# A change to a kernel

A Trainium2 kernel in raw Bass. Each change is traced through the code before it is run; then its result is given, and at the end why.

## The inputs

From the reference program:

~~~python
kernel_name = 'mk_seq_postln_d1_jaxref_r4_3b8f8a'
~~~

The reference program's inputs, by name, type and shape:

~~~text
L0_attn_hidden_states: float32 [8, 512, 512]
L0_attn_in_proj_w: float32 [2048, 512]
L0_attn_conv_w: float32 [1024, 4]
L0_attn_conv_b: float32 [1024]
L0_attn_x_proj_w: float32 [64, 1024]
L0_attn_dt_proj_w: float32 [1024, 32]
L0_attn_dt_proj_b: float32 [1024]
L0_attn_A_log: float32 [1024, 16]
L0_attn_D: float32 [1024]
L0_attn_out_proj_w: float32 [512, 1024]
L0_ffn_gate_w: float32 [8, 512]
L0_ffn_expert_w: float32 [8, 512, 512]
L0_ffn_expert_b: float32 [8, 512]
~~~

## The kernel

This version passes the check below. Parts that the changes do not touch are left out, as marked.

~~~python
from contextlib import ExitStack
import concourse.bass as bass
from concourse import mybir
ALU = mybir.AluOpType
ACT = mybir.ActivationFunctionType
F32 = mybir.dt.float32
U32 = mybir.dt.uint32
I32 = mybir.dt.int32
AX = mybir.AxisListType
P = 128
NB = 8
L = 512
DM = 512
DI = 2 * DM
NS = 16
RANK = DM // 16
TAPS = 4
NE = 8
TOP = 2
KD = DM // P
ND = DI // P
NT = L // P
KX = RANK + 2 * NS
HALF = DI // DM
# ... lines 25 to 29 left out
BANKS = 2
AHEAD = 2
# ... lines 32 to 38 stand in the diff
PAIR = NT // 2
HL = L // 2
# ... lines 41 to 44 left out
ENGINES = ("sp", "pe", "act", "pool", "dve")
def each(name, n):
# ... lines 47 to 66 stand in the diff
    t, e = LAST_DEN[x[1]]
    of_tile = [i for i, (u, _) in enumerate(LAST_DEN) if u == t and i < x[1]]
# ... lines 69 to 72 left out
def tasks(x, alone):
    name, k = x[0], x[-1] if len(x) > 1 else 0
    t = k // HALF if name in ("yT", "gy", "sz") else None
    mm, turn = 0.88, 0.6
    ev = "dve" if alone else "act"
# ... lines 78 to 86 stand in the diff
        "storeE": [("sp", 0.5, [(("ln2", k), "act", 0.1)])],
        "next_z": [("sp", 0.5, [(("yT", HALF * NT - 1), "pe", 0.1), (("row", 60 + 12 * k), "dve", 0)])],
        "next_res": [("sp", 0.5, [(("bias", k), "sp", 2.5)])],
        "gather0": [("pool", 1.6, [(("fin", k), "sp", 4), (("finE", k), "sp", 4)])],
# ... lines 91 to 97 stand in the diff
        "sz": [("sp", 0.5, [(("gy", k - 2), "pool", 0.1)])],
        "gy": [] if alone else [("pool", 1.4, [(("sz", k), "sp", 5), (("szE", k // HALF), "act", 6), (("row", 2 * (t + 1) if t is not None else 0), "dve", 0.1)])],
        "yT": [("pe", turn, [(("gy", k), "pool", 0.1), (("out", k // 2 - 2), "pe", 0)] + [(("moeL", LAST_LATE), "pe", 0)] * alone), ("act", 0.6, [(x, "pe", 0.1)])],
# ... lines 101 to 112 stand in the diff
        "scatter": [("pool", 1.1, [(("scale", k), "act", 0.1), (("place",), "dve", 0.1)])],
        "load_E": [("sp", 2.5, [(("place",), "dve", 0.1), (("x", KD - 1), "pe", 0.1), (("x", ND - 1), "pe", 0.1), (("moeL", TILES - 1), "pe", 0.1)])],
# ... lines 115 to 119 left out
        "gyF": [("pool", 1.4, [(("row", 132 + 4 * (k // HALF)), "dve", 0.1), (("next_z", NT - 1), "sp", 4)])],
        "yTF": [("pe", turn, [(("gyF", k), "pool", 0.1), (("outF", k // HALF - 1), "pe", 0), (("moeL", TILES - 1), "pe", 0)]), ("act", 0.6, [(x, "pe", 0.1)])],
# ... lines 122 to 134 stand in the diff
        "biasF": [("pe", mm, [(("wTF", 0), "act", 0.1)]), ("dve", 0.7, [(x, "pe", 0.1), (("scaleF", TOP * k + 1), "act", 0.1)])],
        "load_EF": [("sp", 1.0, [(("placeF",), "dve", 0.1), (("moe", TILES - 3 + k), "pe", 0.1)])],
# ... lines 137 to 155 left out
        "moeL": [("pe", mm, [(("xsL", k), "act", 0.1), (("row", 4), "dve", 0), (("moeL", k - 2), "sp", 7)] if name == "moeL" else []),
                 ("act", 0.6, [(x, "pe", 0.1), (("moeL", k - 2), "sp", 4)] if name == "moeL" else []), ("sp", 1.5, [(x, "act", 0.1)])],
# ... lines 158 to 183 stand in the diff
TICK = 0.1
RELU_V = 3
# ... lines 186 to 193 left out
def plan(pieces, steps, pace, weave=False):
    todo, done, rows = {e: [] for e in ENGINES}, {}, {e: [] for e in ENGINES}
    for x in pieces:
        for e, cost, after in tasks(x, not steps):
# ... lines 198 to 204 left out
    parts = part_rows(halved)
    part_number = {row: r for r, row in enumerate(parts)}
    every = {"sp": 8, "pool": 2} if halved else {"sp": 8}
    added, users, turns, current, tokens, now, moved = {}, [], [], None, 0.0, 0.0, 0.0
    def ended(x, e, delay=0):
        if x[0] == "row":
            return not steps or added.get(x[1], 1e9) + delay <= now
        return x[0] not in MAIN and (x, e) not in exists or done.get((x, e), 1e9) + delay <= now
    def main_ready(e):
# ... lines 214 to 227 left out
        if e == "act":
            return ended(("scan", r - 2), "dve") if r > 1 else True
# ... lines 230 to 236 stand in the diff
    def start_main(e):
        r = main[e]
# ... lines 239 to 252 left out
    def may_start(x):
        if x[0] in TURNED:
            if not steps:
# ... lines 256 to 262 stand in the diff
    while any(todo.values()) or current:
        for e in ENGINES:
            if free[e] > now + 1e-6:
                continue
            ready = steps and main_ready(e)
            if e == "dve" and ready and tokens > 0:
                ready = not any(all(ended(*p) for p in after) for _, _, after in todo["dve"])
            if e == "pe" and ready and not current:
                ready = not any(x[0] in TURNED and following[e, x[0]] == x[1] and may_start(x) and all(ended(*p) for p in after) for x, _, after in todo["pe"])
# ... lines 272 to 278 left out
            if e == "pe" and current and not ahead:
                x, cost, share = current
# ... lines 281 to 319 left out
    def __init__(self, pieces, pace, blocks, next_blocks, steps=STEPS):
        order, users, turns = plan(pieces, steps, pace, steps > STEPS)
        self.steps = steps
# ... lines 323 to 335 left out
        self.place = {x: (s, k) for s in range(SLOTS) for k, x in enumerate(self.blocks[s])}
        self.after = {x: (self.blocks[s] + next_blocks[s:s + 1])[k + 1:k + 2] for x, (s, k) in self.place.items()}
        self.rows = {engine: [[(x, share) if engine == "pe" else x for row, x, share in order[engine] if row == k] for k in range(steps or 1)] for engine in ENGINES}
# ... lines 339 to 351 left out
def named(pieces, *names):
    return [x for x in pieces if x[0] in names]
TOKENS = tokens(*range(LATE))
# ... lines 355 to 368 stand in the diff
          "hd": each("load_F", len(KEPT)), "hm": tokens(*range(TILES, LAST_LATE))}
def by_urgency(bonus):
# ... lines 371 to 373 left out
        for e, cost, after in tasks(x, False):
# ... lines 375 to 378 left out
    for key, (_, after) in work.items():
# ... lines 380 to 383 left out
    def tail(key):
# ... lines 385 to 391 left out
SEG_TWO = Segment(by_urgency({"py": 23045, "Zb": 42908, "m0": 424, "ld": -89903, "o0": 58638, "o1": -28239, "ln": -41367, "sc": 41547, "mb": -67317, "pd": -3340, "lx": 59578, "px": -51479, "ps": 88843, "m1": -38198, "Za": -3010, "m2": 23879, "m3": -35493, "mw": 11990, "pp": -55598, "sk": -122854}), 0.38, W_TWO + W_O + GAP + [experts(2, LATE)], [x[0] for x in W_L])
# ... lines 393 to 399 stand in the diff
                   + [x for t in range(NT) for x in (("fsum2", t), ("fsq2", t), ("fln2", t), ("fstore", t))] + [(name, t) for t in range(PAIR) for name in ("gatherF0", "gatherF1")] + END, 0, W_LAST, [], 0)
# ... lines 401 to 415 left out
class When:
# ... lines 417 to 420 left out
        self.tail, self.home, self.before = seg is SEG_LAST, self, before
        self.final = Final(self) if seg is SEG_EPI else None
    def rows(self, engine):
        for step in range(self.seg.steps or 1):
            yield step, self.seg.rows[engine][step]
    def bank(self, piece):
        k = self.seg.use[piece]
        return k % BANKS, self.bank_base + k // BANKS + 1
    def turn(self, piece):
        k = self.seg.turned[piece]
        if not self.seg.steps:
            return k % 2, 0, self.turned_base + (k + 1)
        return 1 - self.seg.part_at[self.seg.turned_at[piece]] % 2, self.seg.nth[piece] % 2, self.turned_base + (k + 1)
# ... lines 434 to 444 left out
        self.seg, self.home, self.tail = home.seg, home, True
        self.b, self.e, self.d, self.odd = NB, NB - 1, NB - 2, NB % 2
    def bank(self, piece):
        return self.home.bank((OF_HALF[piece[0]],) + piece[1:])
    def turn(self, piece):
        return self.home.turn((OF_HALF[piece[0]],) + piece[1:])
# ... lines 451 to 464 left out
def build(nc, hid, hidT, w_inT, conv_w, conv_b, w_xT, w_dtT, dt_b, A_log, D, w_outT, gateT, w_expT, exp_b, ident_c, before_c, ramp_c, out):
    with ExitStack() as ctx:
        def sb(name, shape, dt=F32):
            return ctx.enter_context(nc.sbuf_tensor(name, shape, dt))
        def sem(name):
            return ctx.enter_context(nc.semaphore(name))
# ... lines 471 to 474 left out
        gate = sb("gate", [P, KD, NE])
        ident = sb("ident", [P, P])
        before = sb("before", [P, P])
        ones = sb("ones", [P, P])
# ... lines 479 to 487 left out
        rows = sb("rows", [P, L])
        xdbl, wTs = rows[0:KX, :], rows[KX:P, :]
        side = [sb(f"side{s}", [P, L]) for s in range(2)]
# ... lines 491 to 497 left out
        Ct = [sb(f"Ct{s}", [P, NT, NS]) for s in range(2)]
# ... lines 499 to 512 left out
        hits = sb("hits", [P, NT, NE])
        gap = sb("gap", [P, NT])
        eg = sb("eg", [P, NT])
        den = sb("den", [P, NT])
# ... lines 517 to 520 left out
        over = sb("over", [P, NE, NT])
# ... lines 522 to 524 left out
        row = sb("row", [P, NT, NE])
        place = sb("place", [P, 2, NT, TOP], U32)
# ... lines 527 to 539 left out
        def third(w, j):
            if w.seg is SEG_FIRST:
                return (zs[0], zs[1], spare[1])[j % 3][:, :]
            return hT[:, 1 + j % 3, :]
# ... lines 544 to 551 left out
        def x1_turned(w, t):
            return y[w.odd][:, t, 0:DM] if w.tail else tokT[:, t, :]
# ... lines 554 to 575 left out
        hTp = [ctx.enter_context(nc.psum_tensor(f"hTp{s}", [P, DI], F32)) for s in range(2)]
        bank = [ctx.enter_context(nc.psum_tensor(f"bank{s}", [P, 512], F32)) for s in range(BANKS)]
        b_dram = nc.dram_tensor("b_scratch", (NB, NS, L), F32).ap()
# ... lines 579 to 610 left out
        b_stored = sem("b_stored")
# ... lines 612 to 624 left out
        turned_taken = sem("turned_taken")
# ... lines 626 to 643 left out
        hits_ready = sem("hits_ready")
# ... lines 645 to 658 left out
        def tok(t):
            return slice(t * P, (t + 1) * P)
# ... lines 661 to 701 left out
        def _(sync):
# ... lines 703 to 735 left out
            def piece(w, x):
# ... lines 737 to 896 left out
                elif name == "load_T":
# ... lines 898 to 900 left out
                    sync.wait_ge(scattered, w.e * (16 * TOP * NT) + 16 * TOP * NT)
# ... lines 902 to 904 left out
                elif name == "bias":
# ... lines 906 to 909 left out
                    sync.dma_start(x1_dram[w.e, tok(t), :], res[:, t, :]).then_inc(x1_stored[t], 16)
                elif name in ("moe", "moeL"):
# ... lines 912 to 922 left out
                    rows, stored, _ = results_of(w, k, w.e if name == "moe" else w.d)
                    sync.dma_start(results_dram(w.e if name == "moe" else w.d)[k * P:(k + 1) * P, :] if k < TILES else ys_half[(k - TILES) * P:(k - TILES + 1) * P, :], rows).then_inc(stored, 16)
            def period(w):
                for step, pieces in w.rows("sp"):
                    m, j = step // ND, step % ND
                    if w.seg.steps and not w.seg.halved and j == 0:
                        if not (w.seg is SEG_PRO and m == 0):
                            sync.wait_ge(dbu_done, w.b * (NS * ND) + m * ND)
                            sync.sem_inc(seen_sp, 1)
# ... lines 932 to 937 stand in the diff
                if w.seg is SEG_FIRST:
                    sync.wait_ge(b_stored, 16)
# ... lines 940 to 948 left out
        def _(pe):
            def accumulate(dst, lhs, rhs, n, share=None):
                for k in range(n) if share is None else (share,):
                    mm = nc.tensor.matmul(dst, lhs(k), rhs(k), start=(k == 0), stop=(k == n - 1))
                return mm
            def state_part(b, q, halved, first, turns):
# ... lines 955 to 962 left out
                if not (isinstance(turns, int) and turns == 0):
                    pe.wait_ge(turned_taken, turns)
                for j in range(ND):
                    mm = nc.tensor.transpose(hTp[q % 2][:, tok(j)], hst[n % 2][:, j, start:start + P], ident[:, :])
                mm.then_inc(hT_done, 1)
# ... lines 968 to 1004 left out
            def piece(w, x, share):
# ... lines 1006 to 1017 left out
                if block:
                    slot_w, loads = w.weights(block)
                    W = slot_of(w if loads is not None else w.before, slot_w)
# ... lines 1021 to 1033 left out
                elif name == "xproj":
# ... lines 1035 to 1041 left out
                    if w.seg is SEG_FIRST:
                        pe.wait_ge(x_ready, share + 1)
                    if w.seg is SEG_FIRST:
                        mm = accumulate(ps[0:KX, :], lambda k: w_x(True)[:, k, :], lambda k: u[1 - w.odd][:, k, :], ND, share)
                    else:
                        mm = accumulate(ps[:, :], w_x_wide, lambda k: u[1 - w.odd][:, k, :], ND, share)
                elif name == "Ct":
# ... lines 1049 to 1051 left out
                    for t in range(NT):
                        mm = nc.tensor.matmul(ps[:, t * NS:(t + 1) * NS], rows[:, tok(t)], ident[:, RANK + NS:KX], start=True, stop=True)
                elif name == "dt":
# ... lines 1055 to 1059 left out
                    mm = nc.tensor.matmul(ps[:, :], w_rows[:, j * P:(j + 1) * P], rows[:, :], start=True, stop=True)
                elif name in ("z", "zb"):
# ... lines 1062 to 1064 left out
                    mm = accumulate(ps[:, :], lambda k: hT[:, k, tok(t)], lambda k: W[:, k, :], KD, share)
                elif name == "out":
                    t = x[1]
                    if share == 0:
                        pe.wait_ge(turned_taken, w.turn(("yT", HALF * t + 1))[2])
                        for h in range(0 if w.tail else HALF):
                            slot_w, loads = w.weights(("Wo", h))
                            pe.wait_ge(w_loaded[slot_w], loads * 16)
# ... lines 1073 to 1081 stand in the diff
                    mm = accumulate(ps[:, t * NE:(t + 1) * NE], lambda k: x1_turned(w, t)[:, tok(k)], lambda k: gate[:, k, :], KD)
                elif name == "wT":
                    first, end_t, g = group_of(x)
                    pe.wait_ge(wt_ready, w.e + 1 + g)
                    for t in range(first, end_t):
                        mm = nc.tensor.matmul(ps[0:NE, tok(t)], wt[:, t, :], ident[:, :], start=True, stop=True)
                elif name == "bias":
                    t = x[1]
                    sy, vy = w.bank(("wT",)) if not w.tail else w.bank(("wT", 1)) if t >= PAIR else w.bank(("wT", 0))
# ... lines 1091 to 1102 stand in the diff
                        pe.wait_ge(turned_taken, w.turn(("xsT", k))[2])
                    mm = accumulate(ps[:, :], lambda i: tokT[:, k % NT, tok(i)], lambda i: W[:, i, :], KD, share)
                elif name == "den":
                    t = LAST_DEN[x[1]][0]
                    if share == 0:
                        pe.wait_ge(turned_taken, w.turn(("x1T", t))[2])
                    mm = accumulate(ps[:, :], lambda i: x1_turned(w, t)[:, tok(i)], lambda i: W[:, i, :], KD, share)
                elif name == "moeL":
                    k = x[1]
                    if share == 0:
                        pe.wait_ge(turned_taken, w.turn(("xsL", k))[2])
                    mm = accumulate(ps[:, :], lambda i: side[k % 2][:, tok(i)], lambda i: W[:, i, :], KD, share)
                if share == SHARES.get(name, 1) - 1 and not (name == "logits" and x[1] % PAIR < PAIR - 1):
                    mm.then_inc(bank_full[s], 1)
# ... lines 1117 to 1133 left out
        def _(act):
            for j in range(KD):
                act.dma_start(delta[0][:, 0:KD, tok(j)], block_src(("Wx", 0))[:, :, tok(j)]).then_inc(head_w[j], 16)
# ... lines 1137 to 1139 left out
            def row_total(base, t, rows):
                nc.scalar.activation(rows, rows, ACT.Copy, accum_out=total[:, base, t:t + 1]).then_inc(total_ready[base], 1)
            def row_squares(count, base, t, rows):
# ... lines 1143 to 1155 stand in the diff
                name = x[0]
                if name in FIRST_HALF:
# ... lines 1158 to 1165 left out
                if name in TURNED:
                    slot, half, count = w.turn(x)
                    ps = turned_slot(w, slot, half)
                    act.wait_ge(turned_full, count)
# ... lines 1170 to 1179 left out
                if name == "x":
                    j = x[1]
                    nc.scalar.activation(u[1 - w.odd][:, j, :], ps[:, :], ACT.Identity, bias=cb[:, j:j + 1], scale=cw[:, j, TAPS - 1:TAPS]).then_inc(tap0_done, 1)
                elif name == "sig":
                    j, base = x[1], w.p * (3 * ND) + 3 * x[1]
# ... lines 1185 to 1191 left out
                    nc.scalar.activation(a, u[1 - w.odd][:, j, :], ACT.Exp, scale=-1.0).then_inc(sig_step, 1)
                elif name == "sig2":
                    j, base = x[1], w.p * (3 * ND) + 3 * x[1]
# ... lines 1195 to 1200 stand in the diff
                    if not (isinstance(w.p, int) and w.p == 0):
                        act.wait_ge(b_stored, w.p * 16)
                    nc.scalar.activation(xdbl[:, :], ps[0:KX, :], ACT.Copy).then_inc(bank_taken[s], 1)
                elif name == "yinit":
                    j = x[1]
                    nc.scalar.activation(y[1 - w.odd][:, :, j * P:(j + 1) * P], ps.rearrange("p (t d) -> p t d", t=NT),
                                         ACT.Copy).then_inc(turned_taken, 1)
                elif name == "skip":
                    j = x[1]
                    act.wait_ge(x_ready, w.p * ND + ND)
                    if j > 1:
                        act.wait_ge(turned_full, w.turn(("yinit", j - 2))[2])
# ... lines 1213 to 1215 left out
                    nc.scalar.activation(side[j % 2][:, :], u[1 - w.odd][:, j, :], ACT.Copy, scale=dskip[:, j:j + 1]).then_inc(xd_ready, 1)
                elif name == "dt":
                    j, a = x[1], third(w, x[1])
                    if not (w.seg is SEG_FIRST and j < 3):
                        act.wait_ge(delta_ready, w.p * ND + (j - 2))
                    if j == 0 and w.seg in (SEG_TWO, SEG_FULL):
# ... lines 1222 to 1233 stand in the diff
                        if j == ND - EARLY:
                            act.wait_ge(negA_ready, 2)
                        early_decay(j - (ND - EARLY))
                elif name in ("z", "zb"):
# ... lines 1238 to 1244 left out
                            act.wait_ge(z_ready, b * (HALF * NT) + (i - 1))
                            act.wait_ge(z_stored[i % 2], b * (16 * NT))
# ... lines 1247 to 1258 stand in the diff
                    nc.scalar.activation(side[x[1] % 2][:, :], ps, ACT.Copy).then_inc(turned_taken, 1)
                elif name == "x1T":
                    nc.scalar.activation(x1_turned(w, x[1]), ps, ACT.Copy).then_inc(turned_taken, 1)
                elif name == "yT":
                    nc.scalar.activation(y_turned(w, x[1]), ps, ACT.Copy).then_inc(turned_taken, 1)
                elif name == "xsT":
                    nc.scalar.activation(tokT[:, x[1] % NT, :], ps, ACT.Copy).then_inc(turned_taken, 1)
                elif name == "sq1":
                    act.wait_ge(total_ready[0], w.e * NT + (x[1] + 1))
                    row_squares(w.e * NT + (x[1] + 1), 0, x[1], res[:, x[1], :])
                elif name == "sum1":
# ... lines 1270 to 1275 stand in the diff
                    act.wait_ge(gathered[x[1]], w.d * (16 * TOP) + 16 * TOP)
                    row_total(1, x[1], rows_of(w, x[1]))
# ... lines 1278 to 1283 stand in the diff
                    if x[1] < PAIR:
                        act.wait_ge(half_gathered[x[1]], 32)
# ... lines 1286 to 1288 left out
                    row_total(0, x[1], res[:, x[1], :])
                elif name == "fsq2":
# ... lines 1291 to 1296 stand in the diff
                    if i == 0:
                        act.wait_ge(mix_ready, w.e + 1)
                        act.wait_ge(x1_ready, w.e * NT + (PAIR if w.tail else NT))
                        act.wait_ge(gy_done, w.e * (HALF * NT) + HALF * (PAIR if w.tail else NT))
                        for k in range(2):
                            act.wait_ge(z_stored[k], (w.b + 2) * (16 * NT) if w.seg in (SEG_TWO, SEG_FULL) else NB * (16 * NT))
                    nc.scalar.activation(staging(w, i), res[:, i // TOP, :], ACT.Copy, scale=mix[:, i // TOP, i % TOP:i % TOP + 1]).then_inc(staged, 1)
# ... lines 1304 to 1307 left out
                elif name in ("moe", "moeL"):
                    rows, stored, count = results_of(w, x[1], w.e if name == "moe" else w.d)
                    if x[1] >= 2 or w.seg is SEG_EPI:
                        act.wait_ge(stored, count - 16)
# ... lines 1312 to 1314 left out
                    nc.scalar.activation(rows, ps[:, :], ACT.Copy).then_inc(bank_taken[s], 1)
                elif name == "szE":
# ... lines 1317 to 1323 left out
                    act.dma_start(early_z(t, 0, HALF), z_dram[w.e, tok(t), :].rearrange("p (k n) -> p k n", k=HALF)).then_inc(early_in[t], 16)
# ... lines 1325 to 1503 left out
        def _(dve):
# ... lines 1505 to 1521 left out
            ROUTE_STEPS = 2 * NT + 11
# ... lines 1523 to 1736 left out
~~~

## The check

Each version is built for the chip and then run in the instruction-level simulator with its race detector on. The run must end, and the outputs must be finite and agree with the reference within bounds. A version can fail by a data race, a semaphore race, a deadlock, NaN or inf, wrong values, a read of memory that it has not written, or a refusal by the build. The simulator fills memory that was never written with NaN and refuses most reads of bytes that still belong to an earlier tile.

## Change 1, to the kernel above

~~~diff
--- before.py
+++ after.py
@@ -32,7 +32,7 @@
 SLOTS = 17
 USES_BANK = ("z", "zb", "moeL", "den", "countF", "biasF", "out", "outF", "gate", "gateF", "wTF", "count", "wT", "bias", "moe", "x", "xproj", "Ct", "dt")
 TURNED = ("yT", "x1T", "xsT", "xsL", "yinit", "yTF", "x1TF")
-FIRST_HALF = {"gyF": "gy", "yTF": "yT", "outF": "out", "sumF": "sum1", "sqF": "sq1", "lnF": "ln1", "x1TF": "x1T", "logF": "logits", "gateF": "gate", "routeF": "route", "wTF": "wT", "countF": "count", "placeF": "place", "scaleF": "scale", "scatterF": "scatter", "biasF": "bias"}
+FIRST_HALF = {"gyF": "gy", "yTF": "yT", "outF": "out", "sumF": "sum1", "sqF": "sq1", "rsF": "rs1", "lnF": "ln1", "x1TF": "x1T", "logF": "logits", "gateF": "gate", "routeF": "route", "wTF": "wT", "countF": "count", "placeF": "place", "scaleF": "scale", "scatterF": "scatter", "biasF": "bias"}
 OF_HALF = {v: k for k, v in FIRST_HALF.items()}
 STEPS = NS * ND
 NH = NT
@@ -47,20 +47,20 @@
     return [(name, j) for j in range(n)]
 def per_tile(*names):
     return [(name, t) for t in range(NT) for name in names]
-END_EPI = [x for g in range(0, NT, 2) for name in ("finE", "gather0", "gather1", "sum2", "sq2", "ln2", "storeE") for x in ((name, g), (name, g + 1))]
-END = [x for g in range(0, NT, 2) for name in ("fin", "gather0", "gather1", "sum2", "sq2", "ln2", "store") for x in ((name, g), (name, g + 1))]
+END_EPI = [x for g in range(0, NT, 2) for name in ("finE", "gather0", "gather1", "sum2", "sq2", "rs2", "ln2", "storeE") for x in ((name, g), (name, g + 1))]
+END = [x for g in range(0, NT, 2) for name in ("fin", "gather0", "gather1", "sum2", "sq2", "rs2", "ln2", "store") for x in ((name, g), (name, g + 1))]
 MIX = [("load_Wo",)] + each("load_res", NT) + [x for t in range(NT) for x in (("sz", 2 * t), ("sz", 2 * t + 1), ("gy", 2 * t), ("gy", 2 * t + 1),
                                                                              ("yT", 2 * t), ("yT", 2 * t + 1), ("out", t))] \
-    + per_tile("sum1", "sq1", "ln1") + each("x1T", NT) + [("gate",), ("count",), ("place",), ("route",)] + each("scale", TOP * NT) + each("scatter", TOP * NT)
+    + per_tile("sum1", "sq1", "rs1", "ln1") + each("x1T", NT) + [("gate",), ("count",), ("place",), ("route",)] + each("scale", TOP * NT) + each("scatter", TOP * NT)
 def tokens(*tiles):
     return [x for k in tiles + (None,) * bool(tiles) for x in [("xsT", k)] * (k is not None) + [("moe", k - 1 if k is not None else tiles[-1])] * (k != tiles[0])]
 LATE = TILES - 4
 ROUTED = [("load_E",), ("load_T",), ("wT",)] + each("bias", NT) + [("load_E2",)]
 MOE, MOE_EARLY = ROUTED + tokens(*range(TILES)), ROUTED + tokens(*range(LATE))
 MOE_LATE = [({"xsT": "xsL", "moe": "moeL"}[x[0]], x[1]) for x in tokens(*range(LATE, TILES))]
-Z = [x for i in range(HALF * NT) for x in (("z", i), ("z2", i))]
-ZB = [x for i in range(HALF * NT) for x in (("zb", i), ("zb2", i))]
-PRO = [("load_hx",), ("load_Wx",)] + each("x", ND) + [x for j in range(ND) for x in (("sig", j), ("sig2", j))] + [("load_wx",), ("xproj",), ("Ct",)] + each("skip", ND) + each("yinit", ND) + [x for j in range(ND) for x in (("dt", j), ("dt2", j))]
+Z = [x for i in range(HALF * NT) for x in (("z", i), ("z1", i), ("z2", i), ("z3", i))]
+ZB = [x for i in range(HALF * NT) for x in (("zb", i), ("zb1", i), ("zb2", i), ("zb3", i))]
+PRO = [("load_hx",), ("load_Wx",)] + each("x", ND) + [x for j in range(ND) for x in (("sig", j), ("sig2", j), ("sig3", j))] + [("load_wx",), ("xproj",), ("Ct",)] + each("skip", ND) + each("yinit", ND) + [x for j in range(ND) for x in (("dt", j), ("dt1", j), ("dt2", j), ("dt3", j))]
 def den_tasks(x, mm):
     if x[0] != "den":
         return []
@@ -78,9 +78,9 @@
     def silu(name, before_pe, before_act):
         if x[0] != name:
             return []
-        own = [(x, "pe", 0.1), ((name + "2", k - 1), "act", 0), ((name, k - 2), "pool", 0.1), ((name, k - 2), "sp", 4)]
-        return [("pe", mm, before_pe + [((name + "2", k - 2), "act", 0), ((name, k - 3), "pool", 0)]), ("act", 1.25, own + before_act),
-                ("pool", 1.3, [((name + "2", k), "act", 0.1)]), ("sp", 0.5, [(x, "pool", 0.1)])]
+        own = [(x, "pe", 0.1), ((name + "3", k - 1), "act", 0), ((name, k - 2), "pool", 0.1), ((name, k - 2), "sp", 4)]
+        return [("pe", mm, before_pe + [((name + "3", k - 2), "act", 0), ((name, k - 3), "pool", 0)]), ("act", 0.63, own + before_act),
+                ("pool", 1.3, [((name + "3", k), "act", 0.1)]), ("sp", 0.5, [(x, "pool", 0.1)])]
     return {
         "fin": [("sp", 0.5, [(("gate", 1), "dve", 8), (("moeL", ALL_TILES - 2), "sp", 4), (("moeL", ALL_TILES - 1), "sp", 4)] if alone else [(("row", 4), "dve", 0)] + [(("moeL", k), "sp", 4) for k in (TILES - 2, TILES - 1)] if k < 2 else [(("store", k - 2), "sp", 3.5)])],
         "finE": [("sp", 0.5, [(("gy", HALF * NT - 1), "pool", 0.1), (("moeL", TILES - 2), "sp", 4), (("moeL", TILES - 1), "sp", 4)])],
@@ -91,7 +91,8 @@
         "gather1": [("pool", 1.6, [(("gather0", k), "pool", 4.5)])],
         "sum2": [("act", 0.75, [(("gather1", k), "pool", 4.5)])],
         "sq2": [("act", 1.0, [(("sum2", k), "act", 0.1)])],
-        "ln2": [("act", 1.5, [(("sq2", k), "act", 0.1)])],
+        "rs2": [("act", 0.95, [(("sq2", k), "act", 0.1)])],
+        "ln2": [("act", 0.85, [(("rs2", k), "act", 0.1)])],
         "store": [("sp", 0.5, [(("ln2", k), "act", 0.1)])],
         "load_Wo": [("sp", 1.0, [(("sz", 1), "sp", 0)] * (not alone))],
         "load_res": [("sp", 0.5, [(("sz", 1), "sp", 0)] * (not alone))],
@@ -101,12 +102,13 @@
         "out": [("pe", mm, [(("yT", 2 * k + 1), "act", 0.1), (("load_Wo",), "sp", 11), (("WoE",), "act", 8)]), ("dve", 0.7, [(x, "pe", 0.1), (("load_res", k), "sp", 6)])],
         "sum1": [("act", 0.7, [(("out", k), "dve", 0.1)])],
         "sq1": [("act", 1.0, [(("sum1", k), "act", 0.1)])],
-        "ln1": [("act", 1.5, [(("sq1", k), "act", 0.1)])],
+        "rs1": [("act", 0.95, [(("sq1", k), "act", 0.1)])],
+        "ln1": [("act", 0.85, [(("rs1", k), "act", 0.1)])],
         "x1T": [("pe", turn, [(("ln1", k), "act", 0.1), (("out", k // 2 + 2), "pe", 0)][:1 if alone else 2] if name == "x1T" else []), ("act", 0.6, [(x, "pe", 0.1)])],
         "logits": [("pe", 1.2, [(("x1T", k), "act", 0.1)])],
-        "gate": [("pe", 3.0, [(("x1T", t), "act", 0.1) for t in range(NT)])] * (not alone)
+        "gate": [("pe", 0.9, [(("x1T", t), "act", 0.1) for t in range(NT)])] * (not alone)
                 + [("dve", 2.6 - 0.8 * alone, [(x, "pe", 0.1), (("logits", PAIR * k + 1), "pe", 0.1)]), ("act", 0.3, [(x, "dve", 0.1)])],
-        "count": [("pe", 2.2, [(("gate",), "dve", 0.1)])],
+        "count": [("pe", 1.1, [(("gate",), "dve", 0.1)])],
         "place": [("dve", 1.8, [(("count",), "pe", 0.1)])],
         "route": [("dve", 1.2, [(("place",), "dve", 0), (("gate", k) if alone else ("gate",), "act", 0.1)])],
         "scale": [("act", 0.75, [(("route",), "dve", 0.1), (("store", NT - 1), "sp", 4) if alone else (("z", HALF * NT - 1), "sp", 4)])],
@@ -122,13 +124,14 @@
         "outF": [("pe", mm, [(("yTF", 2 * k + 1), "act", 0.1)]), ("dve", 0.7, [(x, "pe", 0.1), (("next_res", k), "sp", 6)])],
         "sumF": [("act", 0.7, [(("outF", k), "dve", 0.1)])],
         "sqF": [("act", 1.0, [(("sumF", k), "act", 0.1)])],
-        "lnF": [("act", 1.5, [(("sqF", k), "act", 0.1)])],
+        "rsF": [("act", 0.95, [(("sqF", k), "act", 0.1)])],
+        "lnF": [("act", 0.85, [(("rsF", k), "act", 0.1)])],
         "x1TF": [("pe", turn, [(("lnF", k), "act", 0.1)]), ("act", 0.6, [(x, "pe", 0.1)])],
         "logF": [("pe", 1.2, [(("x1TF", k), "act", 0.1)])],
         "gateF": [("dve", 1.8, [(("logF", 1), "pe", 0.1)]), ("act", 0.3, [(x, "dve", 0.1)])],
         "routeF": [("dve", 1.2, [(("gateF", 0), "act", 0.1), (("placeF",), "dve", 0)])],
         "wTF": [("pe", 0.7, [(("routeF", 0), "dve", 0.1)]), ("act", 0.6, [(x, "pe", 0.1)])],
-        "countF": [("pe", 1.2, [(("gateF", 0), "dve", 0.1)])],
+        "countF": [("pe", 0.6, [(("gateF", 0), "dve", 0.1)])],
         "placeF": [("dve", 1.8, [(("countF",), "pe", 0.1), (("sum2", NT - 1), "act", 0)])],
         "scaleF": [("act", 0.75, [(("routeF", 0), "dve", 0.1)])],
         "scatterF": [("pool", 1.1, [(("scaleF", k), "act", 0.1), (("placeF",), "dve", 0.1)])],
@@ -158,26 +161,33 @@
         "z": silu("z", [(("moeL", TILES - 2 + k // NT), "sp", 7), (("load_hx",), "sp", 6)] if name == "z" else [],
                   [(("moeL", TILES - 1), "act", 0), (("zb", HALF * NT - 2 + k), "pool", 0.1), (("zb", HALF * NT - 2 + k), "sp", 4)] if name == "z" and k < 2 else []),
         "zb": silu("zb", [], []),
-        "z2": [("act", 1.3, [(("z", k), "act", 0)])],
-        "zb2": [("act", 1.3, [(("zb", k), "act", 0)])],
+        "z1": [("act", 0.62, [(("z", k), "act", 0)])],
+        "z2": [("act", 0.65, [(("z1", k), "act", 0)])],
+        "z3": [("act", 0.65, [(("z2", k), "act", 0.1)])],
+        "zb1": [("act", 0.62, [(("zb", k), "act", 0)])],
+        "zb2": [("act", 0.65, [(("zb1", k), "act", 0)])],
+        "zb3": [("act", 0.65, [(("zb2", k), "act", 0.1)])],
         "load_hx": [("sp", 0.5, [(("sz", 1), "sp", 0), (("zb", HALF * NT - 1), "pe", 0.1)])],
         "next_Wx": [("sp", 0.5, [(("z", NT - 1 + NT * k), "pe", 0.1)])],
         "load_Wx": [("sp", 1.0, [(("out", NT - 1), "pe", 0.1)])],
         "x": [("pe", mm, [(("load_hx",), "sp", 7), (("load_Wx",), "sp", 13), (("next_Wx", k // KD), "sp", 8)]), ("act", 0.8, [(x, "pe", 0.1)]), ("dve", 2.3, [(x, "act", 0.1)])],
-        "sig": [("act", 0.65, [(("x", k), "dve", 0.1), (("sig2", k - 1), "act", 0), (("sig", k - 2), "pool", 0.1)] + [(("z", HALF * NT - 2 + k), "pool", 0.1)] * (k < 2) if name == "sig" else []), ("pool", 1.3, [(("sig2", k), "act", 0.1)])],
-        "sig2": [("act", 1.3, [(("sig", k), "act", 0)])],
+        "sig": [("act", 0.65, [(("x", k), "dve", 0.1), (("sig3", k - 1), "act", 0), (("sig", k - 2), "pool", 0.1)] + [(("z", HALF * NT - 2 + k), "pool", 0.1)] * (k < 2) if name == "sig" else []), ("pool", 1.3, [(("sig3", k), "act", 0.1)])],
+        "sig2": [("act", 0.65, [(("sig", k), "act", 0.1)])],
+        "sig3": [("act", 0.65, [(("sig2", k), "act", 0.1)])],
         "load_wx": [("sp", 0.5, [(("z", HALF * NT - 1), "pe", 0.1), (("x", ND - 1), "pe", 0.1)])],
-        "xproj": [("pe", mm, [(("sig", ND - 1), "pool", 0.1), (("load_wx",), "sp", 5)]), ("act", 0.6, [(x, "pe", 0.1), (("bias", NT - 1), "pe", 0.1)]), ("sp", 0.5, [(x, "act", 0.1)])],
+        "xproj": [("pe", mm, [(("sig", ND - 1), "pool", 0.1), (("load_wx",), "sp", 5), (("bias", NT - 1), "pe", 0)]), ("act", 0.6, [(x, "pe", 0.1), (("bias", NT - 1), "pe", 0.1)]), ("sp", 0.5, [(x, "act", 0.1)])],
         "Ct": [("pe", 0.5, [(("xproj",), "act", 0.1)]), ("dve", 0.3, [(x, "pe", 0.1)])],
-        "skip": [(ev, 0.75, [(("sig", ND - 1), "pool", 0.1), (("yinit", k - 2), "pe", 0.1), (("z", HALF * NT - 1), "act", 0.1)] if name == "skip" else [])],
+        "skip": [(ev, 0.75, [(("sig", ND - 1), "pool", 0.1), (("yinit", k - 2), "pe", 0.1), (("z1", HALF * NT - 1), "act", 0.1)] if name == "skip" else [])],
         "yinit": [("pe", turn, [(("skip", k), ev, 0.1)]), (ev, 0.6, [(x, "pe", 0.1), (("yT", HALF * NT - 1), "act", 0)])],
-        "dt": [("pe", mm, [(("xproj",), "act", 0.1), (("dt2", k - 2), "act", 0), (("dt", k - 3), "pool", 0)] if name == "dt" else []), ("act", 1.4, [(x, "pe", 0.1), (("dt2", k - 1), "act", 0), (("dt", k - 3), "pool", 0.1), (("out", NT - 1), "pe", 0.1)] if name == "dt" else []),
-               ("pool", 1.3 if alone else 2.6, [(("dt2", k), "act", 0.1), (("skip", k), ev, 0.1)])] + [("dve", 1.3, [(("dt2", k), "act", 0.1)])] * alone,
-        "dt2": [("act", 1.3, [(("dt", k), "act", 0)])],
+        "dt": [("pe", mm, [(("xproj",), "act", 0.1), (("dt3", k - 2), "act", 0), (("dt", k - 3), "pool", 0)] if name == "dt" else []), ("act", 0.7, [(x, "pe", 0.1), (("dt3", k - 1), "act", 0), (("dt", k - 3), "pool", 0.1), (("out", NT - 1), "pe", 0.1)] if name == "dt" else []),
+               ("pool", 1.3 if alone else 2.6, [(("dt3", k), "act", 0.1), (("skip", k), ev, 0.1)])] + [("dve", 1.3, [(("dt3", k), "act", 0.1)])] * alone,
+        "dt1": [("act", 0.7, [(("dt", k), "act", 0)])],
+        "dt2": [("act", 0.65, [(("dt1", k), "act", 0)])],
+        "dt3": [("act", 0.65, [(("dt2", k), "act", 0.1)])],
     }[name]
-SHARES = {"z": 4, "zb": 4, "x": 4, "out": 8, "moe": 4, "moeL": 4, "den": 4, "outF": 8, "xproj": 8}
+SHARES = {"z": 4, "zb": 4, "x": 4, "out": 8, "moe": 4, "moeL": 4, "den": 4, "outF": 8, "xproj": 8, "gate": 4, "count": 2, "countF": 2}
 RELEASE = {"x": ("x", "dve"), "out": ("out", "dve"), "gate": ("gate", "dve"), "count": ("place", "dve"), "bias": ("bias", "dve"), "den": ("den", "dve"), "countF": ("placeF", "dve"), "biasF": ("biasF", "dve"), "outF": ("outF", "dve"), "gateF": ("gateF", "dve"), "wTF": ("wTF", "act"), "Ct": ("Ct", "dve"),
-           "z": ("z", "act"), "zb": ("zb", "act"), "moeL": ("moeL", "act"), "wT": ("wT", "act"), "moe": ("moe", "act"), "xproj": ("xproj", "act"), "dt": ("dt", "act")}
+           "z": ("z1", "act"), "zb": ("zb1", "act"), "moeL": ("moeL", "act"), "wT": ("wT", "act"), "moe": ("moe", "act"), "xproj": ("xproj", "act"), "dt": ("dt1", "act")}
 MOVED = {"load_Wo": 8, "load_res": 1, "sz": 1, "load_hx": 4, "fin": 1, "store": 1, "finE": 1, "storeE": 1, "z": 1, "zb": 1, "next_Wx": 4, "load_Wx": 8, "load_E": 8, "load_E2": 4,
          "load_T": 2, "xsT": 1, "xsL": 1, "moe": 5, "moeL": 5, "bias": 1, "load_F": 4, "next_z": 2, "next_res": 1, "load_EF": 4, "load_TF": 2, "load_D": 3, "B": 1}
 MAIN = ("exp", "dbu", "B", "part", "scan")
@@ -230,7 +240,7 @@
         if e == "pool":
             return ended(("scan", r - 4), "dve") if r > 3 else True
         if e == "sp":
-            return r == 0 or ended(("dbu", 8 * r - 1), "pool", 0.1)
+            return r == 0 or ended(("dbu", 8 * r - 1), "pool", 0.1) and (r < steps // 8 - 1 or ended(("xproj",), "sp", 2.5))
         if e == "pe":
             return (parts[r] % ND or r == 0 or ended(("scan", parts[r] - 1), "dve", 0.15)) and (r < 2 or added.get(parts[r - 1], 1e9) + 0.1 <= now) and all(ended(x, "act", 0.1) for x in turns[-2:])
         return ended(("exp", r), "act", 0.1) and ended(("dbu", r), "pool", 0.1) and (r % 2 or r < 2 or ended(("part", r // 2 - 1), "pe", 0.15))
@@ -256,7 +266,7 @@
                 return len(turns) < 2 or ended(turns[-2], "dve" if turns[-2][0] == "yinit" else "act", 0.1)
             row = row_of("pe")
             here = [y for r, y, _ in rows["pe"] if r == row and y[0] in TURNED]
-            return added.get(row, 1e9) + 0.1 <= now and (len(here) < 2 or ended(here[-2], "act", 0.1))
+            return added.get(row, 1e9) + 0.1 <= now and (len(here) < 2 or row == parts[-1] and ended(here[-2], "act", 0.1))
         if x[0] in ("logits", "logF") and x[1] % PAIR:
             return True
         return len(users) < BANKS or ended((RELEASE[users[-BANKS][0]][0],) + users[-BANKS][1:], RELEASE[users[-BANKS][0]][1], 0.1)
@@ -355,14 +365,14 @@
 GROUPS = {"L0": MOE_LATE[:4], "L1": MOE_LATE[4:], "E0": END[:len(END) // 2], "E1": END[len(END) // 2:], "EE": END_EPI[:len(END) // 2], "EF": END_EPI[len(END) // 2:], "ld": named(MIX, "load_Wo", "load_res"),
           "o0": [x for x in MIX if x[0] in ("sz", "gy", "yT", "out") and x[1] < (2 if x[0] == "out" else 4)],
           "o1": [x for x in MIX if x[0] in ("sz", "gy", "yT", "out") and x[1] >= (2 if x[0] == "out" else 4)],
-          "ln": named(MIX, "sum1", "sq1", "ln1", "x1T", "gate", "count", "place", "route"), "sc": named(MIX, "scale", "scatter"), "Za": Z[:HALF * NT], "Zb": Z[HALF * NT:],
-          "lx": named(PRO, "load_hx", "load_wx") + each("next_Wx", HALF), "lW": named(PRO, "load_Wx"), "px": named(PRO, "x"), "ps": named(PRO, "sig", "sig2"),
-          "pp": named(PRO, "xproj", "Ct"), "sk": named(PRO, "skip"), "py": named(PRO, "yinit"), "pd": named(PRO, "dt", "dt2"),
+          "ln": named(MIX, "sum1", "sq1", "rs1", "ln1", "x1T", "gate", "count", "place", "route"), "sc": named(MIX, "scale", "scatter"), "Za": Z[:2 * HALF * NT], "Zb": Z[2 * HALF * NT:],
+          "lx": named(PRO, "load_hx", "load_wx") + each("next_Wx", HALF), "lW": named(PRO, "load_Wx"), "px": named(PRO, "x"), "ps": named(PRO, "sig", "sig2", "sig3"),
+          "pp": named(PRO, "xproj", "Ct"), "sk": named(PRO, "skip"), "py": named(PRO, "yinit"), "pd": named(PRO, "dt", "dt1", "dt2", "dt3"),
           "mb": named(ROUTED, "bias", "load_E2"), "mw": named(ROUTED, "load_E", "load_T", "wT"),
           "m0": TOKENS[:6], "m1": TOKENS[6:12], "m2": TOKENS[12:18], "m3": TOKENS[18:], "ZB": ZB, "Z": Z,
           "m4": tokens(*range(LATE, TILES)), "lz": [("szE", 0), ("szE", 1), ("WoE",), ("szE", 2), ("szE", 3)], "lr": named(MIX, "load_res"), "oe": [x for x in MIX if x[0] in ("gy", "yT", "out") and x[1] < (2 if x[0] == "out" else 4)], "of": [x for x in MIX if x[0] in ("gy", "yT", "out") and x[1] >= (2 if x[0] == "out" else 4)],
           "lb": named(PRO, "load_hx", "load_wx"), "nz": each("next_z", NT) + each("next_res", NT),
-          "h0": each("gyF", NT) + each("yTF", NT) + each("outF", PAIR), "h1": [(name, t) for t in range(PAIR) for name in ("sumF", "sqF", "lnF", "x1TF", "logF")] + [("gateF", 0), ("countF",), ("placeF",), ("routeF", 0)],
+          "h0": each("gyF", NT) + each("yTF", NT) + each("outF", PAIR), "h1": [(name, t) for t in range(PAIR) for name in ("sumF", "sqF", "rsF", "lnF", "x1TF", "logF")] + [("gateF", 0), ("countF",), ("placeF",), ("routeF", 0)],
           "h2": each("scaleF", TOP * PAIR) + each("scatterF", TOP * PAIR), "h3": [("wTF", 0)] + each("biasF", PAIR), "hl": [("load_TF",)] + each("load_EF", 3),
           "m5": tokens(*range(TILES))[:15], "m6": tokens(*range(TILES))[15:],
           "we": named(ROUTED, "load_E"), "wt": named(ROUTED, "load_T"), "ww": named(ROUTED, "wT"), "w2": named(ROUTED, "load_E2"), "bi": named(ROUTED, "bias"),
@@ -393,7 +403,7 @@
 SEG_FULL = Segment(by_urgency({"pp": -10390, "sk": -20915, "L0": 30876, "L1": -1699, "m0": -4874, "m1": -1377, "Zb": 8543, "py": -1361, "m2": -12569, "pd": -12545, "mb": -6204, "m3": 18895, "mw": -611, "ld": -12029, "o0": 5409, "o1": 12917, "ln": 9049, "sc": -52266, "lx": 10140, "px": 5525, "ps": -9849, "Za": -18093, "E0": -10085, "E1": -2724}), 1.13, W_FULL + W_O + GAP + [experts(2, LATE)], [x[0] for x in W_L])
 SEG_EPI = Segment(by_urgency({"lz": -14, "L0": -106, "lr": 72, "oe": 116, "of": -111, "ln": -46, "sc": 76, "wt": -52, "we": -117, "w2": -173, "ww": 150, "nz": -5, "bi": 72, "L1": 12, "EE": 77, "EF": 121, "h0": 49, "h1": 120, "h2": -40, "h3": 117, "hl": 146, "hd": 117, "m5": 126, "m6": -14, "hm": 119}), 2,
                   W_EPI + W_O + GAP + [experts(2, LAST_LATE), KEPT_IN[15], KEPT_IN[16]], [W_LATE[0][0], W_LATE[1][0]] + [None] * 12 + [W_LATE[2][0]], 2 * STEPS)
-LAST_ROWS = [x for t in range(PAIR, NT) for x in [("yT", HALF * t + h) for h in range(HALF)] + [("out", t), ("sum1", t), ("sq1", t), ("ln1", t), ("x1T", t), ("logits", t)]]
+LAST_ROWS = [x for t in range(PAIR, NT) for x in [("yT", HALF * t + h) for h in range(HALF)] + [("out", t), ("sum1", t), ("sq1", t), ("rs1", t), ("ln1", t), ("x1T", t), ("logits", t)]]
 SEG_LAST = Segment([("load_D", e) for e in GONE] + LAST_ROWS + [("gate", 1), ("route", 1), ("wT", 1)]
                    + [({"xsT": "xsL", "moe": "moeL"}[x[0]], x[1]) for x in tokens(*range(LAST_LATE, ALL_TILES))]
                    + [x for i in range(len(LAST_DEN)) for x in [("den", i)] + [("bias", t) for t in range(NT) if ("den", i) in last_den(t)]]
@@ -932,6 +942,7 @@
                         if m + 1 < w.seg.states:
                             load_B(w.b, m + 1)
                         else:
+                            sync.wait_ge(b_stored, w.p * 16 + 16)
                             load_B(w.p, 0)
                     for x in pieces:
                         piece(w, x)
@@ -1073,9 +1084,10 @@
                     mm = accumulate(ps[:, :], lambda k: y_turned(w, HALF * t + k // KD)[:, tok(k % KD)],
                                     lambda k: slot_of(w.home, 2 + k // KD)[:, k % KD, :], ND, share)
                 elif name == "gate":
-                    pe.wait_ge(turned_taken, w.turn(("x1T", NT - 1))[2])
-                    for t in range(NT):
-                        mm = accumulate(ps[:, t * NE:(t + 1) * NE], lambda k: x1_turned(w, t)[:, tok(k)], lambda k: gate[:, k, :], KD)
+                    if share == 0:
+                        pe.wait_ge(turned_taken, w.turn(("x1T", NT - 1))[2])
+                    t = share
+                    mm = accumulate(ps[:, t * NE:(t + 1) * NE], lambda k: x1_turned(w, t)[:, tok(k)], lambda k: gate[:, k, :], KD)
                 elif name == "logits":
                     t = x[1]
                     pe.wait_ge(turned_taken, w.turn(("x1T", t))[2])
@@ -1091,12 +1103,14 @@
                     pe.wait_ge(bank_taken[sy], vy)
                     mm = nc.tensor.matmul(ps[:, :], wTs[:, tok(t)], expb, start=True, stop=True)
                 elif name == "count":
-                    pe.wait_ge(hits_ready, w.e + 1 + w.tail)
-                    for t in range(NT):
-                        mm = nc.tensor.matmul(ps[:, NT * NE:(NT + 1) * NE], ones[:, :], hits[:, t, :], start=(t == 0), stop=(t == NT - 1))
-                    for i in range(NT):
-                        mm = nc.tensor.matmul(ps[:, i * NE:NT * NE], (ones if i else before)[:, :], hits[:, 0:NT - i, :],
-                                              start=(i == 0), stop=(i == NT - 1))
+                    if share == 0:
+                        pe.wait_ge(hits_ready, w.e + 1 + w.tail)
+                        for t in range(NT):
+                            mm = nc.tensor.matmul(ps[:, NT * NE:(NT + 1) * NE], ones[:, :], hits[:, t, :], start=(t == 0), stop=(t == NT - 1))
+                    else:
+                        for i in range(NT):
+                            mm = nc.tensor.matmul(ps[:, i * NE:NT * NE], (ones if i else before)[:, :], hits[:, 0:NT - i, :],
+                                                  start=(i == 0), stop=(i == NT - 1))
                 elif name == "moe":
                     k = x[1]
                     if share == 0:
@@ -1143,13 +1157,14 @@
                 nc.scalar.activation(less[:, base, t:t + 1], total[:, base, t:t + 1], ACT.Copy, scale=-1.0 / DM).then_inc(less_ready[base], 1)
                 act.wait_ge(less_ready[base], count)
                 nc.scalar.activation(unread[:, :], rows, ACT.Square, bias=less[:, base, t:t + 1], accum_out=squares[:, base, t:t + 1], saturate=False).then_inc(squares_ready[base], 1)
-            def normalize(count, base, t, rows, ready):
+            def row_spread(count, base, t):
                 act.wait_ge(squares_ready[base], count)
                 nc.scalar.activation(lnv[:, base, t:t + 1], squares[:, base, t:t + 1], ACT.Ln, bias=eps[:, 0:1], scale=1.0 / DM).then_inc(lnv_ready[base], 1)
                 act.wait_ge(lnv_ready[base], count)
                 nc.scalar.activation(rstd[:, base, t:t + 1], lnv[:, base, t:t + 1], ACT.Exp, scale=-0.5).then_inc(rstd_ready[base], 1)
                 act.wait_ge(rstd_ready[base], count)
                 nc.scalar.activation(shift[:, base, t:t + 1], less[:, base, t:t + 1], ACT.Copy, scale=rstd[:, base, t:t + 1]).then_inc(shift_ready[base], 1)
+            def normalize(count, base, t, rows, ready):
                 act.wait_ge(shift_ready[base], count)
                 nc.scalar.activation(rows, rows, ACT.Identity, bias=shift[:, base, t:t + 1], scale=rstd[:, base, t:t + 1]).then_inc(ready, 1)
             def piece(w, x):
@@ -1195,6 +1210,9 @@
                     a = side[j % 2][:, :]
                     act.wait_ge(sig_step, base + 1)
                     nc.scalar.activation(a, a, ACT.Ln, bias=1.0).then_inc(sig_step, 1)
+                elif name == "sig3":
+                    j, base = x[1], w.p * (3 * ND) + 3 * x[1]
+                    a = side[j % 2][:, :]
                     act.wait_ge(sig_step, base + 2)
                     nc.scalar.activation(a, a, ACT.Exp, scale=-1.0).then_inc(sig_step, 1)
                 elif name == "xproj":
@@ -1222,12 +1240,18 @@
                         so, vo = w.bank(("out", NT - 1))
                         act.wait_ge(bank_full[so], vo)
                     nc.scalar.activation(a, ps[:, :], ACT.Abs, bias=dtb[:, j:j + 1]).then_inc(sp_step, 1)
+                elif name == "dt1":
+                    j = x[1]
+                    s, v = w.bank(("dt", j))
+                    ps = bank[s]
                     if not (w.seg is SEG_FIRST and j >= RELU_V):
                         nc.scalar.activation(delta[1 - w.odd][:, j, :], ps[:, :], ACT.Relu, bias=dtb[:, j:j + 1]).then_inc(bank_taken[s], 1)
                 elif name == "dt2":
                     j, a = x[1], third(w, x[1])
                     act.wait_ge(sp_step, w.p * (2 * ND) + (2 * j + 1))
                     nc.scalar.activation(a, a, ACT.Exp, scale=-1.0).then_inc(sp_step, 1)
+                elif name == "dt3":
+                    j, a = x[1], third(w, x[1])
                     act.wait_ge(sp_step, w.p * (2 * ND) + (2 * j + 2))
                     nc.scalar.activation(a, a, ACT.Ln, bias=1.0).then_inc(sp_ready, 1)
                     if w.seg is SEG_FIRST and j >= ND - EARLY:
@@ -1247,12 +1271,18 @@
                     base = b * (3 * HALF * NT) + 3 * i
                     a = side[i % 2][:, :]
                     nc.scalar.activation(a, ps[:, :], ACT.Exp, scale=-1.0).then_inc(zsig_step, 1)
+                elif name in ("z1", "zb1"):
+                    i, (s, v) = x[1], w.bank((name[:-1], x[1]))
+                    ps = bank[s]
                     nc.scalar.activation(zs[i % 2][:, :], ps[:, :], ACT.Copy).then_inc(bank_taken[s], 1)
                 elif name in ("z2", "zb2"):
                     i, base = x[1], (w.p if name == "z2" else w.b) * (3 * HALF * NT) + 3 * x[1]
                     a = side[i % 2][:, :]
                     act.wait_ge(zsig_step, base + 1)
                     nc.scalar.activation(a, a, ACT.Ln, bias=1.0).then_inc(zsig_step, 1)
+                elif name in ("z3", "zb3"):
+                    i, base = x[1], (w.p if name == "z3" else w.b) * (3 * HALF * NT) + 3 * x[1]
+                    a = side[i % 2][:, :]
                     act.wait_ge(zsig_step, base + 2)
                     nc.scalar.activation(a, a, ACT.Exp, scale=-1.0).then_inc(zsig_step, 1)
                 elif name == "xsL":
@@ -1270,6 +1300,8 @@
                     s, v = w.bank(("out", x[1]))
                     act.wait_ge(bank_taken[s], v)
                     row_total(0, x[1], res[:, x[1], :])
+                elif name == "rs1":
+                    row_spread(w.e * NT + (x[1] + 1), 0, x[1])
                 elif name == "ln1":
                     normalize(w.e * NT + (x[1] + 1), 0, x[1], res[:, x[1], :], x1_ready)
                 elif name == "sum2":
@@ -1278,6 +1310,8 @@
                 elif name == "sq2":
                     act.wait_ge(total_ready[1], w.d * NT + (x[1] + 1))
                     row_squares(w.d * NT + (x[1] + 1), 1, x[1], rows_of(w, x[1]))
+                elif name == "rs2":
+                    row_spread(w.d * NT + (x[1] + 1), 1, x[1])
                 elif name == "ln2":
                     normalize(w.d * NT + (x[1] + 1), 1, x[1], rows_of(w, x[1]), out_ready)
                 elif name == "fsum2":
@@ -1291,6 +1325,7 @@
                     act.wait_ge(total_ready[0], w.b * NT + (x[1] + 1))
                     row_squares(w.b * NT + (x[1] + 1), 0, x[1], res[:, x[1], :])
                 elif name == "fln2":
+                    row_spread(w.b * NT + (x[1] + 1), 0, x[1])
                     normalize(w.b * NT + (x[1] + 1), 0, x[1], res[:, x[1], :], last_ready)
                 elif name == "scale":
                     i = x[1]
~~~

### Trace

1. The hunks in order.
- FIRST_HALF gains `"rsF": "rs1"`.
- END, END_EPI, MIX, Z, ZB and PRO gain rs1, rs2, z1, z3, zb1, zb3, sig3, dt1 and dt3.
- `silu` and the task table move costs and dependencies to the new names.
- SHARES gains gate 4, count 2 and countF 2. RELEASE points z, zb and dt at z1, zb1 and dt1.
- The planner changes: sp's last main row waits for xproj, and TURNED pieces are limited per row.
- GROUPS and LAST_ROWS gain the new names.
- sync gains `sync.wait_ge(b_stored, w.p * 16 + 16)`.
- PE splits gate and count by share (one PSUM bank, plus tokT and hits).
- ACT splits `normalize`, sig2, dt, dt2, z and z2 (side, zs, delta, third, less, lnv, rstd, shift, and the step semaphores).

No buffer is added.

2. sig chain. sig increments `sig_step`. sig2 waits base+1 and increments. sig3 waits base+2 and increments. For p=0, j=0 the values are 1, 2, 3. For j=1, base=3 and they run to 6. For j=7, base=21 and they end at 24. Could sig(1) slip between sig2(0) and sig3(0)? The task for sig lists `(("sig3", k - 1), "act", 0)`, so it is planned after sig3 of the previous j. sig3 defines `j, base` and `a` itself. This closes.

3. z chain. z writes side[i%2] by Exp. z1 copies ps into zs[i%2] and increments bank_taken. z2 and z3 carry the Ln and the Exp. `zsig_step` takes three increments per i. For b=0, i=3, base=9 and z3 waits 11. Does z1 find its bank? `w.bank((name[:-1], x[1]))` turns "zb1" into ("zb", i), which PE uses, so s is the same. The bank_full wait belongs to z, earlier on ACT's queue, and z1 depends on z. PE cannot refill the bank, since bank_taken rises only in z1. RELEASE names z1, so the planner agrees. The waits for the zs slot, `act.wait_ge(z_ready, ...)` and `act.wait_ge(z_stored[i % 2], ...)`, stay in z, ahead of z1. Could another piece write zs between z and z1? scale may stage there, but it waits for both `z_stored` counts, which need all z stores. This closes.

4. Handover from zb to z. z(0) has no z3(-1), and its code waits z_ready >= 7 when b is 1. Could it run before zb3(7), so that `zsig_step` counts mix? The task asks for zb(6) to be stored, plus 4 µs. zb(7) needs about 2.6 µs of ACT and may start during zb(6)'s Pool work. The old form had the same total, 1.25+1.3, against 0.63+0.62+0.65+0.65 now. The planner's choice among ready pieces is left out, so a small risk remains that the printed lines cannot settle.

5. dt chain. dt writes Abs into third and makes `sp_step` 2j+1. dt1 writes Relu into delta[1-odd] and releases the bank. dt2 waits 2j+1 and makes 2j+2. dt3 waits 2j+2 and increments sp_ready. For j=0 the values are 1, 2; for j=7, 15, 16. dt(k) follows dt3(k-1), so the counts stay in order. In SEG_FIRST with j >= 3, dt1 emits nothing, and the release is by a DVE line that is left out. The ACT condition is the old one, unchanged. third rotates by j%3, and `delta_ready` >= p*ND + (j-2) still guards it in dt. dt3 defines `j, a` before its Ln. `early_decay` stays after that Ln and uses j, which is defined. This closes.

6. Row statistics. row_spread waits squares_ready >= count. It writes lnv, waits lnv_ready, writes rstd, waits rstd_ready, writes shift and increments shift_ready. normalize waits shift_ready >= count, then reads shift and rstd. The Trainium skill's Vector page says a ScalarE accumulator output used as the next op's `scale` operand without a semaphore is read stale. Is a wait lost in the split? squares to lnv, lnv to rstd, rstd to shift and shift to rows all keep theirs. If rs1(1) falls between rs1(0) and ln1(0), shift_ready is 2 while ln1(0) waits 1. It reads column t=0, already complete, so that is harmless. Callers: ln1, ln2 and fln2, where fln2 now calls row_spread first. lnF maps to ln1, with rsF mapped to rs1 and listed in h1 before it. LAST_ROWS and both END lists hold the rs pieces. Counts use w.e for rs1 and w.d for rs2, matching sq1 and sq2.

7. Coverage of groups. Z has 8*4=32 entries and the split is at 2*8=16, hence i=0..3 and 4..7 as before. END has 32 entries and half is 16, a boundary of g. ps holds sig3; pd holds dt1 and dt3; ln takes rs1 through the named list. No piece is lost.

8. gate shares. Share 0 waits turned_taken for x1T(3). Share t writes columns t*8..t*8+7 with its own start and stop. Does the start of share 1 harm share 0? The skill's PSUM page says first_mm clears bits over the whole bank, not data. Share 0's group is closed, so its data stay. Between shares only transposes into hTp or state parts can come, since `current` holds the bank piece. bank_full rises at `share == SHARES.get(name, 1) - 1`, that is share 3. gate on the tail has no PE task.

9. count shares. Share 0 waits hits_ready and writes columns 32..39, four matmuls, start to stop. Share 1 starts with i=0 over columns 0..31. Then i=1 adds from 8, i=2 from 16 and i=3 from 24, all inside what i=0 started. It reads hits after the same wait on the same queue. countF is renamed count, and both have 2 shares, so the final share signals once. Whether the name is remapped before or after the lookup does not matter.

10. The new sync wait. It sits at m=15, step 120, in segments with steps that are not halved. Who raises b_stored to p*16+16? The sp part of xproj for batch p. Is it emitted before step 120? The planner now holds sp's r=15 until `ended(("xproj",), "sp", 2.5)`, so xproj's row comes earlier. Does r=15 starve this segment? It loads the next batch's state 0, while the loads for m up to 15 were issued by r=14, so xproj's own chain does not need it. EPI is halved and skips the branch. SEG_FIRST has no steps and keeps its own wait for 16. For p=1 the wait is 32, after stores for batches 0 and 1. It strengthens a DRAM read-after-write order.

11. TURNED limit. `len(here) < 2 or row == parts[-1] and ended(...)` admits no more than before. In the last row the old rule holds, so planning can still finish. Slots `nth % 2` then have at most two users per ordinary row. The turned_taken waits on PE are untouched.

12. xproj's added dependency on bias(NT-1) at PE only delays it. skip now waits for the last z1, which is the later ACT read in z's first half. side is protected by sig(ND-1) at Pool, which follows z's Pool work.

13. Weighing. Every moved block keeps its waits and defines its names, and counts match per trip. The riskiest new access is z1's read of ps apart from z, closed by bank_taken rising only there. The riskiest new wait is b_stored, closed by the planner's r=15 condition. What remains open lies in planner lines left out, namely step 4's ordering and whether each schedule completes. The forecast is a pass.

Verdict before the run: it passes the check (chance of passing: 80 in 100).

### Result

The version passed the check.

## Why change 1 passed

A near version failed with a data race:

~~~text
RaceCondition: Single-core race (core 0)
READ(b_scratch) without proper synchronization with prior op WRITE(b_scratch) that updates b_stored to 64, but this READ only waited on b_stored >= 48. Both are SDMA packets (numbered per (queue, engine) ring, over the whole run, in the order their producers registered them): prior is packets on HWDGE queue of SP (qSPDynamicHW) engines 0,1,2,3,4,5,6,7,8,9,10,11,12,13,14,15 (#200 on engine 0); current is packets on HWDGE queue of SP (qSPDynamicHW) engines 0,1,2,3,4,5,6,7,8,9,10,11,12,13,14,15 (#206 on engine 0): the two DMAs spray these bytes over their engines differently (or the simulator doe [cut]
[cut]
~~~

From that version to this one:

~~~diff
--- before.py
+++ after.py
@@ -241,5 +241,5 @@
             return ended(("scan", r - 4), "dve") if r > 3 else True
         if e == "sp":
-            return r == 0 or ended(("dbu", 8 * r - 1), "pool", 0.1)
+            return r == 0 or ended(("dbu", 8 * r - 1), "pool", 0.1) and (r < steps // 8 - 1 or ended(("xproj",), "sp", 2.5))
         if e == "pe":
             return (parts[r] % ND or r == 0 or ended(("scan", parts[r] - 1), "dve", 0.15)) and (r < 2 or added.get(parts[r - 1], 1e9) + 0.1 <= now) and all(ended(x, "act", 0.1) for x in turns[-2:])
@@ -943,4 +943,5 @@
                             load_B(w.b, m + 1)
                         else:
+                            sync.wait_ge(b_stored, w.p * 16 + 16)
                             load_B(w.p, 0)
                     for x in pieces:
~~~

The version holds because the prefetch of the next batch's first state row, `load_B(w.p, 0)`, is now preceded by `sync.wait_ge(b_stored, w.p * 16 + 16)`. Its data are written to `b_scratch` by the sp part of `xproj`. The near version lacks only that wait and the planner term `(r < steps // 8 - 1 or ended(("xproj",), "sp", 2.5))`.

Its message shows a read of `b_scratch` that waited for 48, while the write raises `b_stored` to 64. With w.p = 3 the new wait asks for 3*16+16 = 64, exactly the missing step. Both DMAs were on SP's HWDGE queue, the write at #200 and the read at #206. The store was thus registered first and only its completion was unproved.

The deciding rule is in the Trainium skill's DMA page: two DMAs on one queue are not ordered, and a dependent DMA needs the first one's full completion count. The message places both DMAs on SP's queue and still reports the read as unsynchronized; the part of it that is printed adds that the two spray these bytes over their engines differently.

The wait could instead have hung SP if the store stood after it on SP's own queue. The planner term prevents that: STEPS is 16*8 = 128, so r = 15 is step 120, where m = 15 takes the `else`, and it must follow `xproj` on sp. The kernel before the change had neither line. What protected it is not printed; likely its schedule or a wait in lines left out.

On a chip. No chip run of this version is shown, and a pass in the simulator leaves that open.

The trace in hindsight. The forecast was right. Step 10 decided it: it found the `b_stored` wait at m = 15, step 120, tied it to the planner's r = 15 condition, and called it a DRAM read-after-write order. Recounting gives 16, 32 and 64 for w.p of 0, 1 and 3, which fits the message. Step 4's open doubt about `zsig_step` between zb(7) and z(0), and step 13's about whether each schedule completes, are settled for the checker by the pass. Steps 3 (staging into zs), 4 (the choice among ready pieces), 5 (the DVE release) and 8 (what may run between shares) rested partly on left-out lines.

To carry over. When a change reorders a schedule around a DRAM scratch buffer, check that the DMA reading it waits for the full count of the DMA that wrote those bytes, even on the same queue. Check too that the writing DMA is issued before that wait on the engine that waits.
